# A change to a kernel

A Trainium2 kernel in raw Bass. Each change is traced through the code before it is run; then its result is given, and at the end why.

## The kernel

This version passes the check below. Parts that the changes do not touch are left out, as marked.

~~~python
import concourse.bass as bass
from concourse import mybir
from contextlib import ExitStack
F32 = mybir.dt.float32
ALU = mybir.AluOpType
ACT = mybir.ActivationFunctionType
F16 = mybir.dt.float16
BF16 = mybir.dt.bfloat16
P = 128
TOKENS, FIELDS, EMB, DENSE = 2048, 26, 32, 16
H1, H2, TOP1, TOP2 = 128, 128, 512, 256
TILES = TOKENS // P
TILES_PER_BLOCK = 2
BLOCKS = TILES // TILES_PER_BLOCK
BLOCK = TILES_PER_BLOCK * P
G = P // EMB
STEPS = P // G
# ... lines 18 to 28 stand in the diff
LARGE = FIELDS - NSMALL
PER8, PER10 = 8, 10
SMALL_PARTS = ROWS8 // PER8
assert SMALL_PARTS * PER10 == ROWS10
SMALL_BLOCKS8, SMALL_BLOCKS10 = N8 * PER8, N10 * PER10
SMALL_CHUNKS = SMALL_BLOCKS8 + SMALL_BLOCKS10
SPLITS = 3
LAST_BLOCK = BLOCKS - 1
NA, NB_, NC = 8, 9, 9
# ... lines 38 to 42 left out
WITHIN = WITHIN_BC + NA * (NA + 1) // 2
CROSS = NA * NB_
MIXED = NA + NB_
FIRST = WITHIN + 1
SECOND = CROSS + MIXED
COLS = FIRST + SECOND
ONE = FIELDS
FIELDS1 = FIELDS + 1
# ... lines 51 to 56 stand in the diff
WID_B = FIELDS - B0
ROW_C = ROW_B + NB_ * WID_B
PAIRS = ROW_C + NC * NC
W = PAIRS + 1
GRAM_FIELDS = P // MIXED
# ... lines 62 to 65 left out
FOLDED = 3
UNFOLDED = NC - FOLDED
SHARES = UNFOLDED // FOLDED
FOLD = CROSS // SHARES
# ... lines 70 to 72 left out
DENSE_PAIRS = [(a, b) for a in range(SPLITS) for b in range(SPLITS) if a + b < 2 * SPLITS - 2]
STACK = len(DENSE_PAIRS)
W2_PARTS = (0, 4, 10, 18, FIELDS)
VEC_B1, VEC_B2, VEC_TOP1, VEC_TOP2, VEC_TOP3 = 0, 1, 2, 2 + TOP1 // P, 2 + (TOP1 + TOP2) // P
VECTORS = 2 + (TOP1 + 2 * TOP2) // P
def build(nc, dense, ids, tables, w_top1, w_top2, w1, w2, vectors, ids_small, rows_small, out):
    ctx = ExitStack()
    with ctx:
        def sb(name, shape, dt=F32):
            return ctx.enter_context(nc.sbuf_tensor(name, shape, dt))
        def sem(name):
            return ctx.enter_context(nc.semaphore(name))
        ids_all = sb("ids_all", [P, TILES, FIELDS], mybir.dt.int32)
        rows = [sb(f"rows{i}", [P, FIELDS * EMB]) for i in range(2)]
        raw = sb("raw", [P, STEPS, FIELDS])
        sums_flat = sb("sums", [P, FIELDS1 * W])
# ... lines 89 to 106 stand in the diff
        early = pairs[0].rearrange("p t c -> p (t c)")
        small_rows = early[:, 0:SMALL_CHUNKS * EMB]
        dense_rows = early[:, SMALL_CHUNKS * EMB:SMALL_CHUNKS * EMB + TILES * DENSE].rearrange(
# ... lines 110 to 112 left out
        at = TOKENS // 2
        top1_dense = early[0:DENSE, at:at + TOP1]
        at += TOP1
        top_parts = early[0:DENSE, at:at + SPLITS * TOP1 // 2].bitcast(BF16).rearrange("p (s n) -> p s n", n=TOP1)
        weights1 = sb("weights1", [P, FIELDS1, P])
        gram = sb("gram", [P, BLOCK])
        weights2 = sb("weights2", [P, SLOTS, P])
# ... lines 120 to 133 stand in the diff
        wide1 = late[:, 0:FIELDS1 * FIRST].rearrange("p (j c) -> p j c", c=FIRST)
        wide2 = sb("wide2", [P, SLOTS, ROWS2])
        w1_rows = wide2[:, :, :].rearrange("p c r -> p (c r)")[:, 0:FIELDS * FIELDS]
        w2_t = weights1[:, 0:FIELDS, :]
        dense_t = sb("dense_t", [P, TOKENS], BF16)
        dense_w = sb("dense_w", [P, TOP1], BF16)
        identity_b = sb("identity_b", [P, P], BF16)
        y_now = late[0:1, 8 * BLOCK:9 * BLOCK]
# ... lines 142 to 152 stand in the diff
        diag_cleared = sem("diag_cleared")
        diag_ones = sem("diag_ones")
# ... lines 155 to 160 stand in the diff
        consts_ready = sem("consts_ready")
        pair_w_ready = sem("pair_w_ready")
        pair_w_raw = sem("pair_w_raw")
# ... lines 164 to 166 left out
        wide_ready = sem("wide_ready")
        wide_own = sem("wide_own")
# ... lines 169 to 177 left out
        triples_done = sem("triples_done")
        triples_copied = sem("triples_copied")
# ... lines 180 to 182 left out
        small_split = sem("small_split")
        ids_int_loaded = sem("ids_int_loaded")
        ids_half_ready = sem("ids_half_ready")
# ... lines 186 to 193 stand in the diff
        mlp_copied = sem("mlp_copied")
        y_stored = sem("y_stored")
        dense_jobs = [range(t, t + 4) for t in range(0, TILES, 4)]
        wide1_jobs = [range(j, min(j + 4, FIELDS1)) for j in range(0, FIELDS1, 4)]
        wide2_jobs = [range(j, min(j + 4, SLOTS)) for j in range(0, SLOTS, 4)]
        SUMS_FROM = 0
        DENSE_FROM = SUMS_FROM + FIELDS
# ... lines 201 to 218 stand in the diff
        PIECES = 4
        TENS_BY = (4, 6, 8, 9, 10)
        assert NA // 2 + PIECES == PER8 and TENS_BY[-1] == PER10
        HALF_STEPS = G + 1 + NB_ + NA + PIECES
        def pair_column(l0, d):
            return OFF_A[d] if l0 == A0 else OFF_BC[d] + (NC - d) * (l0 == C0)
        def pair_run(c0, num, row, wid, n, d):
# ... lines 226 to 231 stand in the diff
        def columns_first(q):
            q %= TILES_PER_BLOCK
            return slice(BLOCK + P * q, BLOCK + P * (q + 1))
        def wait_for(eng, semaphore, value):
            if not isinstance(value, int) or value > 0:
                eng.wait_ge(semaphore, value)
        block = ctx.enter_context(nc.Block())
        @block.sync
        def _(sp):
            def load_ids(k):
                sp.dma_start(ids_int[:, :], ids_small[k:k + 1, :].broadcast_to([P, NSMALL * P])
                             ).then_inc(ids_int_loaded, 16)
            def load_w2(n):
                lo, hi = W2_PARTS[n:n + 2]
# ... lines 246 to 252 stand in the diff
            sp.dma_start(small_rows, rows_small).then_inc(small_rows_loaded, 16)
            for n in range(1, len(W2_PARTS) - 1):
                load_w2(n)
# ... lines 256 to 262 stand in the diff
            sp.wait_ge(top_split, 2 * SPLITS - 1)
            for n, (_a, b) in enumerate(DENSE_PAIRS):
                sp.dma_start(dense_w[DENSE * n:DENSE * (n + 1), :], top_parts[:, b, :]).then_inc(dense_w_loaded, 16)
            sp.wait_ge(ids_half_ready, 3)
            load_ids(3)
            def store_y(t):
                sp.wait_ge(mlp_copied, (t + 1) * RESULTS)
                sp.dma_start(out.rearrange("n o -> o n")[:, P * t:P * (t + 1)],
# ... lines 271 to 287 stand in the diff
                if t > 0:
                    store_y(t - 1)
            store_y(TILES - 1)
            sp.wait_ge(y_stored, 16 * TILES)
# ... lines 292 to 310 left out
        def _(dve):
            def set_ones(n):
                for h in (n, n + 1):
                    nc.vector.memset(pairs[h][:, :, WITHIN:FIRST], 1.0).then_inc(ones_ready, 1)
                    nc.vector.memset(pairs[h][:, :, COLS:PADDED], 0.0).then_inc(ones_ready, 1)
# ... lines 316 to 321 stand in the diff
            nc.vector.tensor_copy(identity_b[:, :], identity[:, :]).then_inc(identity_b_ready, 1)
            dve.wait_ge(w1_loaded, 16)
            lm = w1_rows.rearrange("p (l m) -> p l m", m=FIELDS)
# ... lines 325 to 330 left out
            dve.wait_ge(vecs_loaded, 16)
            nc.vector.tensor_copy(pair_w[:, PAIRS:W], vecs[:, VEC_B1:VEC_B1 + 1]).then_inc(pair_w_ready, 1)
            dve.wait_ge(pair_w_raw, 3)
            for l0, n, wid, at in ((A0, NA, FIELDS, 0), (B0, NB_, WID_B, ROW_B), (C0, NC, NC, ROW_C)):
                first = l0 * (FIELDS + 1)
# ... lines 336 to 341 left out
            def step(ins):
                steps[0] += 1
                ins.then_inc(wide_step, 1)
# ... lines 345 to 347 left out
            def add_wide1(groups):
                for second in (False, True):
                    for l0, n, row, wid, others in groups:
                        for c0, num, base, per_l, lo, by in others:
                            for d in range(n - second):
                                e = d + second
                                at = pair_column(l0, e)
                                first = (l0 * W + per_l * e if second else (l0 + e) * W) + base
# ... lines 356 to 379 left out
            def make_wide2():
# ... lines 381 to 410 left out
                nc.vector.tensor_scalar(bias[:, :], vecs[:, VEC_B2:VEC_B2 + 1], float(EMB), None, ALU.mult).then_inc(wide_ready, 1)
# ... lines 412 to 421 left out
            def split_dense():
                dve.wait_ge(dense_loaded, 16)
                at = 0
                for a in range(SPLITS):
                    num = sum(pair[0] == a for pair in DENSE_PAIRS)
# ... lines 427 to 435 left out
            def split_top():
                dve.wait_ge(small_loaded, 16 * SMALL_LOADS)
# ... lines 438 to 444 left out
            def await_ids(i, q, more):
                dve.wait_ge(ids_half_ready, through(i, q, 1, more + 1))
            def find_eight(i, q, more, buf, a, onehots=later_onehots):
                if a == 0 and onehots is later_onehots:
                    wait_for(dve, look_done, through(i, q, 2, 2 * more - 1))
                nc.vector.tensor_scalar(
                    onehots[0][:, a].rearrange("p f n -> p (f n)"), ids_half[buf][:, 0:N8 * P],
                    row_of[0:SMALL_PARTS, a:a + 1], None, ALU.is_equal).then_inc(onehot_ready, 1)
            def find_ten(i, q, more, buf, a, onehots=later_onehots):
                if a == 0 and onehots is later_onehots:
                    wait_for(dve, look_done, through(i, q, 2, 2 * more))
                nc.vector.tensor_scalar(
                    onehots[1][:, a].rearrange("p f n -> p (f n)"), ids_half[buf][:, N8 * P:NSMALL * P],
                    row_of[0:SMALL_PARTS, PER8 + a:PER8 + a + 1], None, ALU.is_equal).then_inc(onehot_ready, 1)
            def find_rows(i, q, more, buf, onehots=later_onehots):
                await_ids(i, q, more)
                for a in range(PER8):
# ... lines 462 to 475 stand in the diff
                nc.vector.transpose(raw[:, :, :].rearrange("p t f -> p f t"),
                                    rows[q % 2][:, :].rearrange("p (f t) -> p f t", t=EMB)
# ... lines 478 to 493 stand in the diff
                    nc.vector.tensor_copy(dst[:, :, FIRST + CROSS:COLS], x[:, :, A0:C0]).then_inc(half_ready, 1)
                    for d in range(NB_):
# ... lines 496 to 509 left out
                    for n in range(PIECES):
                        at = slice(HALF // PIECES * n, HALF // PIECES * (n + 1))
# ... lines 512 to 516 left out
                        if find and h == 0:
                            find_eight(i, q, 2, q % 2, NA // 2 + n)
# ... lines 519 to 526 stand in the diff
            split_small()
            find_rows(0, 1, 0, 1, second_onehots)
# ... lines 529 to 535 stand in the diff
            dve.wait_ge(diag_ones, 2 * G)
            product_tile(0, 0, look=False, find=False)
            make_wide1((C0,))
# ... lines 539 to 545 stand in the diff
            product_tile(LAST_BLOCK, 0, find=False)
            product_tile(LAST_BLOCK, 1, look=False, find=False)
        @block.tensor
        def _(pe):
            pe.wait_ge(identity_ready, 1)
            def take_bank(n):
                if n >= len(ring):
                    pe.wait_ge(ring_emptied, n - len(ring) + 1)
                return ring[n % len(ring)]
            def look_up(i, q, more, group):
                num, per, first = ((N8, PER8, 0), (N10, PER10, SMALL_BLOCKS8))[group]
                pe.wait_ge(onehot_ready, through(i, q, ONEHOTS, more * ONEHOTS + (PER8 if group == 0 else ONEHOTS)))
                wait_for(pe, look_added, through(i, q, 2, 2 * more + group))
                for f in range(num):
# ... lines 560 to 566 stand in the diff
            def look_up_early(k, group):
                num, per, first = ((N8, PER8, 0), (N10, PER10, SMALL_BLOCKS8))[group]
                pe.wait_ge(small_split, 2 * SPLITS - 1)
                pe.wait_ge(onehot_ready, k * ONEHOTS + (PER8 if group == 0 else ONEHOTS))
                for f in range(num):
# ... lines 572 to 578 stand in the diff
                ins.then_inc(look_done, 1)
            pe.wait_ge(pair_w_ready, 4)
# ... lines 581 to 589 left out
            def first_weights_by_feature():
                pe.wait_ge(wide_ready, 1)
                pe.wait_ge(wide_own, OWN_COPIES)
                for n, job in enumerate(wide1_jobs):
                    bank = take_bank(WIDE1_FROM + n)
                    for x, j in enumerate(job):
                        ins = nc.tensor.transpose(bank[0:FIRST, P * x:P * (x + 1)], wide1[:, j, :], identity[:, :])
                    ins.then_inc(ring_filled, 1)
            def second_weights_by_feature():
                pe.wait_ge(wide_ready, 2)
                pe.wait_ge(ring_emptied, WIDE2_FROM)
                for n, job in enumerate(wide2_jobs):
                    bank = take_bank(WIDE2_FROM + n)
                    for x, j in enumerate(job):
                        ins = nc.tensor.transpose(bank[0:ROWS2, P * x:P * (x + 1)], wide2[:, j, :], identity[:, :])
                    ins.then_inc(ring_filled, 1)
                pe.wait_ge(small_loaded, 16 * SMALL_LOADS)
            def dense_by_feature():
                pe.wait_ge(dense_split, 2 * SPLITS - 1)
                pe.wait_ge(identity_b_ready, 1)
                for n, job in enumerate(dense_jobs):
                    pe.wait_ge(ring_emptied, DENSE_FROM + max(n - 1, 0))
                    for x, t in enumerate(job):
                        ins = nc.tensor.matmul(acc_mlp[n % 2][:, P * x:P * (x + 1)],
# ... lines 614 to 638 stand in the diff
                ins.then_inc(triples_done, 1)
# ... lines 640 to 653 stand in the diff
                ins.then_inc(z_done, 1)
            def sum_cross_unfolded():
                cols = columns(-1)
                for c in range(NC):
                    ins = nc.tensor.matmul(acc_z[:, cols], weights2[0:CROSS, c, :], trip2[0:CROSS, c, cols],
                                           start=False, stop=(c == NC - 1))
# ... lines 660 to 666 stand in the diff
                nc.tensor.matmul(acc_z[:, columns_first(q)], weights2[0:GRAM, SLOT_GRAM, :], gram[0:GRAM, cols],
                                 start=False, stop=False)
                nc.tensor.matmul(acc_z[:, columns_first(q)], weights2[0:ALL2, ONE1, :], trip2[0:ALL2, NC, cols],
                                 start=False, stop=True).then_inc(z_done, 1)
            def mlp_result(i, q, r):
                cols = columns(q)
                def copied(n):
                    return through(i, q, RESULTS, n)
                acc = acc_mlp[r % 2]
                if r < RES1:
                    if r == 0:
                        pe.wait_ge(z_copied, through(i, q, 2, 2))
                    wait_for(pe, mlp_copied, copied(max(r - 1, 0)))
                    chunk = slice(P * r, P * (r + 1))
                    nc.tensor.matmul(acc[:, cols], top1[:, 0, chunk], z[:, 0, cols], start=True, stop=False)
                    nc.tensor.matmul(acc[:, cols], top1[:, 1, chunk], z[:, 1, cols], start=False, stop=False)
                    ins = nc.tensor.matmul(acc[:, cols], dense_w[:, chunk],
                                           dense_t[:, bass.ds(through(i, q, P), P)], start=False, stop=True)
                elif r < RES1 + RES2:
                    pe.wait_ge(mlp_copied, copied(RES1))
                    m = r - RES1
                    for k in range(RES1):
                        ins = nc.tensor.matmul(acc[:, cols], top2[:, k, P * m:P * (m + 1)], hid1[:, k, cols],
                                               start=(k == 0), stop=(k == RES1 - 1))
# ... lines 691 to 743 stand in the diff
                for q in range(TILES_PER_BLOCK):
                    tile(i, q)
            for q in range(TILES_PER_BLOCK):
# ... lines 747 to 752 left out
        def _(act):
# ... lines 754 to 756 left out
            def convert_ids(i, q, more):
                buf = (q + more) % 2
                act.wait_ge(ids_int_loaded, through(i, q, 16, 16 * more + 16))
                wait_for(act, onehot_ready, through(i, q, ONEHOTS, ONEHOTS * (more - 1)))
                nc.scalar.copy(ids_half[buf][:, :], ids_int[0:SMALL_PARTS, :]).then_inc(ids_half_ready, 1)
            act.wait_ge(consts_ready, 2)
            for h in range(2):
                nc.scalar.copy(diag[h].rearrange("p t j g -> p (t j g)"),
                               zero_one[:, 0:1].broadcast_to([P, HALF * FIELDS1 * G])).then_inc(diag_cleared, 1)
            act.wait_ge(diag_cleared, 2)
            for h in range(2):
                for g in range(G):
                    lanes = slice(EMB * g, EMB * (g + 1))
                    nc.scalar.copy(diag[h][lanes, :, ONE, g],
                                   zero_one[lanes, 1:2].broadcast_to([EMB, HALF])).then_inc(diag_ones, 1)
# ... lines 772 to 775 left out
            for j in range(FIELDS):
# ... lines 777 to 779 left out
                nc.scalar.copy(sums[:, j, :], bank[:, 0:W]).then_inc(ring_emptied, 1)
# ... lines 781 to 786 left out
            def second_weights_by_feature():
# ... lines 788 to 792 left out
                act.wait_ge(small_loaded, 16 * SMALL_LOADS)
            def dense_by_feature():
                for n in range(len(dense_jobs)):
                    act.wait_ge(ring_filled, DENSE_FROM + n + 1)
                    nc.scalar.copy(dense_t[:, 4 * P * n:4 * P * (n + 1)], acc_mlp[n % 2][:, :]).then_inc(ring_emptied, 1)
# ... lines 798 to 800 left out
            def own_weights(d):
                for l0, n, row, wid in ((A0, NA, 0, FIELDS), (B0, NB_, ROW_B, WID_B), (C0, NC, ROW_C, NC)):
                    if d < n:
                        at = pair_column(l0, d)
# ... lines 805 to 824 stand in the diff
                act.wait_ge(z_done, through(i, q, 2, 1))
                nc.scalar.activation(z[:, 1, cols], acc_z[:, cols], ACT.Identity,
                                     bias=bias[:, 0:1]).then_inc(z_copied, 1)
            def copy_first_sum(i, q):
                cols = columns(q)
                act.wait_ge(z_done, through(i, q, 2, 2))
                nc.scalar.copy(z[:, 0, cols], acc_z[:, columns_first(q)]).then_inc(z_copied, 1)
            def copy_result(i, q, r):
                cols = columns(q)
                act.wait_ge(mlp_done, through(i, q, RESULTS, r + 1))
                if r < RES1:
                    ins = nc.scalar.activation(hid1[:, r, cols], acc_mlp[r % 2][:, cols], ACT.Relu,
                                               bias=bias_top1[:, r:r + 1])
                elif r < RES1 + RES2:
                    m = r - RES1
                    ins = nc.scalar.activation(hid2[:, m, cols], acc_mlp[r % 2][:, cols], ACT.Relu,
                                               bias=bias_top2[:, m:m + 1])
                else:
                    wait_for(act, y_stored, through(i, q, 16))
# ... lines 844 to 860 stand in the diff
            await_sums()
# ... lines 862 to 869 stand in the diff
            copy_second_sum(0, 0)
# ... lines 871 to 882 stand in the diff
            for q in range(TILES_PER_BLOCK):
                tile(LAST_BLOCK, q, look=False)
            copy_second_sum(BLOCKS, -1)
# ... lines 886 to 925 left out
~~~

## The check

Each version is built for the chip and then run in the instruction-level simulator with its race detector on. The run must end, and the outputs must be finite and agree with the reference within bounds. A version can fail by a data race, a semaphore race, a deadlock, NaN or inf, wrong values, a read of memory that it has not written, or a refusal by the build. The simulator fills memory that was never written with NaN and refuses most reads of bytes that still belong to an earlier tile.

## Change 1, to the kernel above

~~~diff
--- before.py
+++ after.py
@@ -18,11 +18,14 @@
 HALF = STEPS // 2
 HALVES = 2 * TILES_PER_BLOCK
 BANK_STEPS = 4
-BANKS_PER_HALF = HALF // BANK_STEPS
-BANKS_PER_TILE = 2 * BANKS_PER_HALF
-BANKS_PER_BLOCK = TILES_PER_BLOCK * BANKS_PER_TILE
+ROUND_STEPS = 2 * BANK_STEPS
+ROUNDS_PER_HALF = HALF // ROUND_STEPS
+ROUNDS_PER_TILE = 2 * ROUNDS_PER_HALF
+DONE = 3
+DONE_PER_TILE = DONE * ROUNDS_PER_TILE
+DONE_PER_BLOCK = TILES_PER_BLOCK * DONE_PER_TILE
 ROWS8, ROWS10 = 1000, 1250
-TABLES8, TABLES10 = (9, 12, 16, 17, 23), (25,)
+TABLES8, TABLES10 = (9, 12, 16, 17, 23), (22, 25)
 ORDER = tuple(f for f in range(FIELDS) if f not in TABLES8 + TABLES10) + TABLES8 + TABLES10
 N8, N10 = len(TABLES8), len(TABLES10)
 NSMALL = N8 + N10
@@ -51,6 +54,7 @@
 KEPT = NC + 1
 STRIP = P // 2
 SECOND_STRIP = STRIP // 2 + 1
+LAST_STRIP = STRIP // 2 + 1
 PADDED = FIRST + STRIP + SECOND_STRIP
 assert FIRST > STRIP and COLS <= PADDED
 ROW_B = NA * FIELDS
@@ -89,18 +93,20 @@
         sums = sums_flat[:, :].rearrange("p (j c) -> p j c", c=W)
         pairs = [sb(f"pairs{i}", [P, HALF, PADDED])[:, :, :] for i in range(2)]
         diag = [sb(f"diag{i}", [P, HALF, FIELDS1, G])[:, :, :, :] for i in range(2)]
-        def onehots_in(flat, at):
-            eight = flat[0:SMALL_PARTS, at:at + SMALL_BLOCKS8 * P // 2].bitcast(BF16).rearrange(
+        WORDS8, WORDS10 = SMALL_BLOCKS8 * P // 2, SMALL_BLOCKS10 * P // 2
+        def onehots_in(flat8, at8, flat10, at10):
+            eight = flat8[0:SMALL_PARTS, at8:at8 + WORDS8].bitcast(BF16).rearrange(
                 "p (a f n) -> p a f n", a=PER8, n=P)
-            at += SMALL_BLOCKS8 * P // 2
-            ten = flat[0:SMALL_PARTS, at:at + SMALL_BLOCKS10 * P // 2].bitcast(BF16).rearrange(
+            ten = flat10[0:SMALL_PARTS, at10:at10 + WORDS10].bitcast(BF16).rearrange(
                 "p (a f n) -> p a f n", a=PER10, n=P)
             return eight, ten
         trip1 = sb("trip1", [P, FIELDS1, BLOCK])
         trip2 = sb("trip2", [P, KEPT, BLOCK])
-        first_onehots = onehots_in(trip1[:, :, :].rearrange("p j n -> p (j n)"), 0)
-        second_onehots = onehots_in(pairs[1].rearrange("p t c -> p (t c)"), 0)
-        later_onehots = onehots_in(sums_flat, 0)
+        late = sb("late", [P, max(FIELDS1 * FIRST, 9 * BLOCK)])
+        flat = trip1[:, :, :].rearrange("p j n -> p (j n)")
+        first_onehots = onehots_in(flat, 0, flat, WORDS8)
+        second_onehots = onehots_in(pairs[1].rearrange("p t c -> p (t c)"), 0, late, 0)
+        later_onehots = onehots_in(sums_flat, 0, sums_flat, WORDS8)
         small_parts = sb("small_parts", [SMALL_PARTS, SMALL_CHUNKS, SPLITS, EMB], BF16)
         ids_int = sb("ids_int", [P, NSMALL * P], mybir.dt.int32)
         ids_half = [sb(f"ids_half{i}", [SMALL_PARTS, NSMALL * P], F16) for i in range(2)]
@@ -120,14 +126,14 @@
         pair_w = sb("pair_w", [P, W])
         identity = sb("identity", [P, P])
         top1 = sb("top1", [P, 2, TOP1])
-        top2 = sb("top2", [P, TOP1 // P, TOP2])
-        vecs = sb("vecs", [P, VECTORS])
+        at = WORDS8 + WORDS10
+        top2 = sums_flat[:, at:at + TOP1 // P * TOP2].rearrange("p (m n) -> p m n", n=TOP2)
+        vecs = sb("vecs", [P, VECTORS + LAST_STRIP])
         bias = sb("bias", [P, 1])
         bias_top1 = vecs[:, VEC_TOP1:VEC_TOP1 + TOP1 // P]
         bias_top2 = vecs[:, VEC_TOP2:VEC_TOP2 + TOP2 // P]
         top3 = vecs[:, VEC_TOP3:VEC_TOP3 + TOP2 // P]
         zero_one = sb("zero_one", [P, 2])
-        late = sb("late", [P, max(FIELDS1 * FIRST, 9 * BLOCK)])
         z = late[:, 0:2 * BLOCK].rearrange("p (m n) -> p m n", n=BLOCK)
         hid1 = late[:, 2 * BLOCK:6 * BLOCK].rearrange("p (m n) -> p m n", n=BLOCK)
         hid2 = late[:, 6 * BLOCK:8 * BLOCK].rearrange("p (m n) -> p m n", n=BLOCK)
@@ -142,11 +148,11 @@
         row_int = sb("row_int", [P, PER8 + PER10], mybir.dt.int32)
         row_of = sb("row_of", [P, PER8 + PER10])
         acc_first = [ctx.enter_context(nc.psum_tensor(f"acc_first{i}", [P, 512], F32)) for i in range(2)]
-        acc_second = [ctx.enter_context(nc.psum_tensor(f"acc_second{i}", [P, 512], F32)) for i in range(2)]
+        acc_second = ctx.enter_context(nc.psum_tensor("acc_second", [P, 512], F32))
         acc_z = ctx.enter_context(nc.psum_tensor("acc_z", [P, 512], F32))
-        acc_look = ctx.enter_context(nc.psum_tensor("acc_look", [P, 512], F32))
+        acc_look = [ctx.enter_context(nc.psum_tensor(f"acc_look{i}", [P, 512], F32)) for i in range(2)]
         acc_mlp = [ctx.enter_context(nc.psum_tensor(f"acc_mlp{i}", [P, 512], F32)) for i in range(2)]
-        ring = [acc_z, acc_look] + acc_mlp
+        ring = [acc_z, acc_look[0]] + acc_mlp
         ids_loaded = sem("ids_loaded")
         w1_loaded = sem("w1_loaded")
         vecs_loaded = sem("vecs_loaded")
@@ -155,6 +161,7 @@
         w2_loaded = [sem(f"w2_loaded{i}") for i in range(len(W2_PARTS) - 1)]
         dense_loaded = sem("dense_loaded")
         small_loaded = sem("small_loaded")
+        top2_loaded = sem("top2_loaded")
         identity_ready = sem("identity_ready")
         identity_ones = sem("identity_ones")
         identity_b_ready = sem("identity_b_ready")
@@ -186,8 +193,8 @@
         onehot_ready = sem("onehot_ready")
         look_done = sem("look_done")
         look_added = sem("look_added")
-        gram_ready = sem("gram_ready")
-        folded = sem("folded")
+        gram_ready = [sem(f"gram_ready{i}") for i in range(TILES_PER_BLOCK)]
+        folded = [sem(f"folded{i}") for i in range(TILES_PER_BLOCK)]
         z_done = sem("z_done")
         z_copied = sem("z_copied")
         mlp_done = sem("mlp_done")
@@ -201,18 +208,16 @@
         WIDE1_FROM = DENSE_FROM + len(dense_jobs)
         WIDE2_FROM = WIDE1_FROM + len(wide1_jobs)
         JOBS = WIDE2_FROM + len(wide2_jobs)
-        SUMS_AFTER = 1
         FIRST_RESULTS = 4
-        EARLY_AFTER = {1: 4, 3: 5, 5: 6}
-        MIDDLE_AFTER, MIDDLE_RESULTS = 4, (0, 1)
-        LAST_RESULTS = (2, 3)
-        SUMS_BY = ((0, 9, 4), (9, 18, 5), (18, FIELDS, 6))
-        EARLY_LOOK8, EARLY_LOOK10 = 6, 2
-        IDS_AFTER = 3
+        EARLY_AFTER = {0: 4, 1: 5, 2: 6}
+        RESULTS_AT_ONCE = 2
+        SUMS_BY = ((0, 6, 2), (6, 11, 3), (11, 16, 4), (16, 21, 5), (21, FIELDS, 6))
+        EARLY_LOOK8 = 1
+        IDS_AFTER = 2
         ONEHOTS = PER8 + PER10
         RES1, RES2 = TOP1 // P, TOP2 // P
         RESULTS = RES1 + RES2 + 1
-        SMALL_LOADS = 3
+        SMALL_LOADS = 2
         LOOK_EARLY = (14, 17)
         IDS_FIRST = 8
         OWN_COPIES = 2 * (NA + NB_ + NC)
@@ -226,6 +231,8 @@
             return sums[:, c0:c0 + num, row + d:row + d + (wid + 1) * (n - d - 1) + 1:wid + 1]
         def through(i, q, each, more=0):
             return i * (TILES_PER_BLOCK * each) + (q * each + more)
+        def own_through(i, q, each):
+            return i * each + (q // TILES_PER_BLOCK + 1) * each
         def columns(q):
             q %= TILES_PER_BLOCK
             return slice(P * q, P * (q + 1))
@@ -246,7 +253,7 @@
                 sp.dma_start(w2_t[:, lo:hi, :], w2[:, lo:hi, :]).then_inc(w2_loaded[n], 16)
             sp.dma_start(ids_all[:, :, :], ids).then_inc(ids_loaded, 16)
             sp.dma_start(w1_rows, w1.rearrange("i l m -> i (l m)")).then_inc(w1_loaded, 16)
-            sp.dma_start(vecs[:, :], vectors).then_inc(vecs_loaded, 16)
+            sp.dma_start(vecs[:, 0:VECTORS], vectors).then_inc(vecs_loaded, 16)
             sp.dma_start(dense_rows, dense).then_inc(dense_loaded, 16)
             load_ids(0)
             load_w2(0)
@@ -256,7 +263,6 @@
             sp.dma_start(top1_dense, w_top1[H1 + H2:H1 + H2 + DENSE, :]).then_inc(small_loaded, 16)
             sp.dma_start(top1[:, :, :], w_top1[0:H1 + H2, :].rearrange("(m p) n -> p m n", p=P)).then_inc(
                 small_loaded, 16)
-            sp.dma_start(top2[:, :, :], w_top2.rearrange("(m p) n -> p m n", p=P)).then_inc(small_loaded, 16)
             for k in (1, 2):
                 sp.wait_ge(ids_half_ready, k)
                 load_ids(k)
@@ -271,17 +277,21 @@
                              y_now[:, columns(t)]).then_inc(y_stored, 16)
             for t in range(TILES):
                 cols = columns(t)
-                sp.wait_ge(triples_copied, 2 * BANKS_PER_TILE * (t + 1))
+                sp.wait_ge(triples_copied, DONE_PER_TILE * (t + 1))
                 for n in range(FOLDED if t < TILES - 1 else 0):
                     for x in range(SHARES):
                         sp.dma_start(trip2[SECOND:FULL, SHARES * n + x, cols],
-                                     trip2[FOLD * x:FOLD * (x + 1), UNFOLDED + n, cols]).then_inc(folded, 16)
+                                     trip2[FOLD * x:FOLD * (x + 1), UNFOLDED + n, cols]).then_inc(folded[t % TILES_PER_BLOCK], 16)
                 for c in range(GRAM_FIELDS):
                     sp.dma_start(gram[MIXED * c:MIXED * (c + 1), cols],
-                                 trip2[CROSS:SECOND, c, cols]).then_inc(gram_ready, 16)
+                                 trip2[CROSS:SECOND, c, cols]).then_inc(gram_ready[t % TILES_PER_BLOCK], 16)
                 for c in range(NC - GRAM_FIELDS):
                     sp.dma_start(trip2[SECOND + MIXED * c:SECOND + MIXED * (c + 1), NC, cols],
-                                 trip2[CROSS:SECOND, GRAM_FIELDS + c, cols]).then_inc(gram_ready, 16)
+                                 trip2[CROSS:SECOND, GRAM_FIELDS + c, cols]).then_inc(gram_ready[t % TILES_PER_BLOCK], 16)
+                if t == 0:
+                    sp.wait_ge(wide_ready, 2)
+                    sp.wait_ge(wide_own, OWN_COPIES)
+                    sp.dma_start(top2, w_top2.rearrange("(m p) n -> p m n", p=P)).then_inc(top2_loaded, 16)
                 if t + 4 <= TILES:
                     sp.wait_ge(ids_half_ready, t + 4)
                     load_ids(t + 4)
@@ -316,6 +326,7 @@
                 dve.wait_ge(ones_ready, 2 * (n + 2))
             for n in range(2):
                 nc.vector.memset(zero_one[:, n:n + 1], float(n)).then_inc(consts_ready, 1)
+            nc.vector.memset(vecs[:, VECTORS:VECTORS + LAST_STRIP], 0.0).then_inc(consts_ready, 1)
             dve.wait_ge(row_int_ready, 2)
             nc.vector.tensor_copy(row_of[:, :], row_int[:, :]).then_inc(row_of_ready, 1)
             dve.wait_ge(identity_ready, 1)
@@ -462,14 +473,14 @@
                     find_eight(i, q, more, buf, a, onehots)
                 for a in range(PER10):
                     find_ten(i, q, more, buf, a, onehots)
-            def add_parts(i, q, more, buf, group, acc=acc_look):
+            def add_parts(i, q, more, buf, group, acc=None):
                 f, num = ((LARGE, N8), (LARGE + N8, N10))[group]
                 dve.wait_ge(look_done, through(i, q, 2, 2 * more + group + 1))
                 nc.vector.tensor_reduce(
                     rows[buf][:, EMB * f:EMB * (f + num)].rearrange("p (f k) -> p f k", k=EMB),
-                    acc[:, 0:num * SPLITS * EMB].rearrange("p (f s k) -> p f k s", s=SPLITS, k=EMB),
+                    (acc_look[group] if acc is None else acc)[:, 0:num * SPLITS * EMB].rearrange("p (f s k) -> p f k s", s=SPLITS, k=EMB),
                     mybir.AxisListType.X, ALU.add).then_inc(look_added, 1)
-            def product_tile(i, q, look=True, find=True, late_look=False):
+            def product_tile(i, q, look=True, find=True):
                 dve.wait_ge(gathered[q], i * (16 * LARGE) + 16 * LARGE)
                 dve.wait_ge(look_added, through(i, q, 2, 2))
                 wait_for(dve, half_ready, i * (HALVES * HALF_STEPS) + 2 * q * HALF_STEPS)
@@ -478,16 +489,15 @@
                                     ).then_inc(raw_ready, 1)
                 dve.wait_ge(raw_ready, i * TILES_PER_BLOCK + (q + 1))
                 dve.sem_inc(rows_free, 1)
-                if look and not late_look:
-                    add_parts(i, q, 1, (q + 1) % 2, 0)
                 for h in range(2):
                     if look and h == 1:
-                        add_parts(i, q, 1, (q + 1) % 2, int(not late_look))
+                        for group in range(2):
+                            add_parts(i, q, 1, (q + 1) % 2, group)
                     x = raw[:, HALF * h:HALF * (h + 1), :]
                     bc = x[:, :, B0:FIELDS].rearrange("p t (s l) -> p t s l", s=2)
                     half = 2 * q + h
                     dst = pairs[half % 2]
-                    wait_for(dve, triples_done, i * (2 * BANKS_PER_BLOCK) + 2 * BANKS_PER_HALF * (half - 1))
+                    wait_for(dve, triples_done, i * DONE_PER_BLOCK + DONE * ROUNDS_PER_HALF * (half - 1))
                     for g in range(G):
                         lanes = slice(EMB * g, EMB * (g + 1))
                         nc.vector.tensor_copy(diag[half % 2][lanes, :, 0:FIELDS, g], x[lanes]).then_inc(half_ready, 1)
@@ -519,8 +529,6 @@
                         if find and h == 1:
                             for a in range(TENS_BY[n], TENS_BY[n + 1]):
                                 find_ten(i, q, 2, q % 2, a)
-                if look and late_look:
-                    add_parts(i, q, 1, (q + 1) % 2, 1)
             split_dense()
             dve.wait_ge(row_of_ready, 1)
             find_rows(0, 0, 0, 0, first_onehots)
@@ -529,7 +537,7 @@
             split_top()
             for k in range(2):
                 for group in range(2):
-                    add_parts(0, k, 0, k, group, (acc_first, acc_second)[group][k])
+                    add_parts(0, k, 0, k, group, (acc_first[k], (acc_second, acc_look[1])[k])[group])
             set_ones(0)
             make_wide1((A0, B0))
             dve.wait_ge(diag_cleared, 2)
@@ -539,7 +547,7 @@
             make_wide2()
             dve.wait_ge(wide_own, OWN_COPIES)
             find_rows(0, 2, 0, 0)
-            product_tile(0, 1, late_look=True)
+            product_tile(0, 1)
             with dve.Fori(1, LAST_BLOCK) as i:
                 for q in range(TILES_PER_BLOCK):
                     product_tile(i, q)
@@ -560,7 +568,7 @@
                     at = SPLITS * EMB * f
                     for a in range(per):
                         ins = nc.tensor.matmul(
-                            acc_look[:, at:at + SPLITS * EMB], later_onehots[group][:, a, f, :],
+                            acc_look[group][:, at:at + SPLITS * EMB], later_onehots[group][:, a, f, :],
                             small_parts[:, first + per * f + a].rearrange("p s k -> p (s k)"),
                             start=(a == 0), stop=(a == per - 1))
                 ins.then_inc(look_done, 1)
@@ -572,7 +580,7 @@
                     at = SPLITS * EMB * f
                     for a in range(per):
                         ins = nc.tensor.matmul(
-                            (acc_first, acc_second)[group][k][:, at:at + SPLITS * EMB],
+                            (acc_first[k], (acc_second, acc_look[1])[k])[group][:, at:at + SPLITS * EMB],
                             (first_onehots, second_onehots)[k][group][:, a, f, :],
                             small_parts[:, first + per * f + a].rearrange("p s k -> p (s k)"),
                             start=(a == 0), stop=(a == per - 1))
@@ -614,25 +622,26 @@
                                                dense_parts[:, t, :, :].rearrange("p s d -> p (s d)"),
                                                identity_b[:, :], start=True, stop=True)
                     ins.then_inc(ring_filled, 1)
-            def triple_banks(i, n):
-                half, s = divmod(n, BANKS_PER_HALF)
+            def triple_round(i, m):
+                half, s = divmod(m, ROUNDS_PER_HALF)
                 if s == 0:
                     pe.wait_ge(half_ready, i * (HALVES * HALF_STEPS) + HALF_STEPS * (half + 1))
-                wait_for(pe, triples_copied, i * (2 * BANKS_PER_BLOCK) + 2 * (n - 1) - 1)
-                for x in range(BANK_STEPS):
-                    t = BANK_STEPS * s + x
-                    for lo, hi in ((0, STRIP), (STRIP, FIRST)):
-                        ins = nc.tensor.matmul(
-                            acc_first[n % 2][lo:hi, FIELDS1 * G * x:FIELDS1 * G * (x + 1)],
-                            pairs[half % 2][:, t, lo:hi],
-                            diag[half % 2][:, t, :, :].rearrange("p j g -> p (j g)"), start=True, stop=True)
-                ins.then_inc(triples_done, 1)
-                wait_for(pe, triples_copied, i * (2 * BANKS_PER_BLOCK) + 2 * (n - 1))
-                for x in range(BANK_STEPS):
-                    t = BANK_STEPS * s + x
+                for b in range(2):
+                    wait_for(pe, triples_copied, i * DONE_PER_BLOCK + (DONE * (m - 1) + b + 1))
+                    for x in range(BANK_STEPS):
+                        t = ROUND_STEPS * s + BANK_STEPS * b + x
+                        for lo, hi in ((0, STRIP), (STRIP, FIRST)):
+                            ins = nc.tensor.matmul(
+                                acc_first[b][lo:hi, FIELDS1 * G * x:FIELDS1 * G * (x + 1)],
+                                pairs[half % 2][:, t, lo:hi],
+                                diag[half % 2][:, t, :, :].rearrange("p j g -> p (j g)"), start=True, stop=True)
+                    ins.then_inc(triples_done, 1)
+                wait_for(pe, triples_copied, i * DONE_PER_BLOCK + DONE * m)
+                for x in range(ROUND_STEPS):
+                    t = ROUND_STEPS * s + x
                     for lo, hi in ((0, STRIP), (STRIP, PADDED - FIRST)):
                         ins = nc.tensor.matmul(
-                            acc_second[n % 2][lo:hi, KEPT * G * x:KEPT * G * (x + 1)],
+                            acc_second[lo:hi, KEPT * G * x:KEPT * G * (x + 1)],
                             pairs[half % 2][:, t, FIRST + lo:FIRST + hi],
                             diag[half % 2][:, t, FIELDS1 - KEPT:FIELDS1, :].rearrange("p j g -> p (j g)"),
                             start=True, stop=True)
@@ -640,14 +649,14 @@
             def sum_triples(i, q, lo, hi):
                 cols = columns(q)
                 if lo == 0:
-                    pe.wait_ge(triples_copied, through(i, q + 1, 2 * BANKS_PER_TILE))
+                    pe.wait_ge(triples_copied, through(i, q + 1, DONE_PER_TILE))
                     wait_for(pe, z_copied, through(i, q, 2))
                 for j in range(lo, hi):
                     nc.tensor.matmul(acc_z[:, cols], weights1[0:FIRST, j, :], trip1[0:FIRST, j, cols],
                                      start=(j == 0), stop=False)
             def sum_cross(i, q):
                 cols = columns(q)
-                pe.wait_ge(folded, through(i, q + 1, 16 * FOLDED * SHARES))
+                pe.wait_ge(folded[q % TILES_PER_BLOCK], own_through(i, q, 16 * FOLDED * SHARES))
                 for c in range(UNFOLDED):
                     ins = nc.tensor.matmul(acc_z[:, cols], weights2[0:FULL, c, :], trip2[0:FULL, c, cols],
                                            start=False, stop=(c == UNFOLDED - 1))
@@ -660,7 +669,7 @@
                 ins.then_inc(z_done, 1)
             def sum_pairs(i, q):
                 cols = columns(q)
-                pe.wait_ge(gram_ready, through(i, q + 1, 16 * NC))
+                pe.wait_ge(gram_ready[q % TILES_PER_BLOCK], own_through(i, q, 16 * NC))
                 pe.wait_ge(z_copied, through(i, q, 2, 1))
                 nc.tensor.matmul(acc_z[:, columns_first(q)], weights1[0:FIRST, ONE, :], trip1[0:FIRST, ONE, cols],
                                  start=True, stop=False)
@@ -691,53 +700,52 @@
                 else:
                     pe.wait_ge(mlp_copied, copied(RES1 + RES2))
                     for k in range(RES2):
-                        ins = nc.tensor.matmul(acc[0:1, cols], top3[:, k:k + 1], hid2[:, k, cols],
+                        ins = nc.tensor.matmul(acc[0:LAST_STRIP, cols],
+                                               vecs[:, VEC_TOP3 + k:VEC_TOP3 + k + LAST_STRIP], hid2[:, k, cols],
                                                start=(k == 0), stop=(k == RES2 - 1))
                 ins.then_inc(mlp_done, 1)
             def tile(i, q, look=True):
-                for n in range(BANKS_PER_TILE):
-                    triple_banks(i, BANKS_PER_TILE * q + n)
-                    if n == SUMS_AFTER:
-                        sum_cross(i, q - 1)
-                        if look:
-                            look_up(i, q, 2, 0)
-                        sum_pairs(i, q - 1)
-                    if n == MIDDLE_AFTER:
-                        for r in MIDDLE_RESULTS:
-                            mlp_result(i, q - 1, r)
-                for r in LAST_RESULTS:
-                    mlp_result(i, q - 1, r)
+                for m in range(ROUNDS_PER_TILE):
+                    triple_round(i, ROUNDS_PER_TILE * q + m)
+                if look:
+                    look_up(i, q, 2, 0)
+                sum_cross(i, q - 1)
+                sum_pairs(i, q - 1)
                 if look:
                     look_up(i, q, 2, 1)
+                for r in range(RESULTS_AT_ONCE):
+                    mlp_result(i, q - 1, r)
                 for lo, hi, r in SUMS_BY:
                     sum_triples(i, q, lo, hi)
                     mlp_result(i, q - 1, r)
             def first_tile():
-                for n in range(BANKS_PER_TILE):
-                    triple_banks(0, n)
+                for m in range(ROUNDS_PER_TILE):
+                    triple_round(0, m)
                 first_weights_by_feature()
                 pe.wait_ge(ring_emptied, WIDE2_FROM)
                 sum_triples(0, 0, 0, FIELDS)
                 second_weights_by_feature()
                 pe.wait_ge(ring_emptied, JOBS)
                 look_up(0, 2, 0, 0)
+                look_up(0, 2, 0, 1)
                 sum_cross(0, 0)
                 sum_pairs(0, 0)
                 pe.wait_ge(dense_w_loaded, 16 * STACK)
                 for r in range(FIRST_RESULTS):
                     mlp_result(0, 0, r)
             def second_tile():
-                for n in range(BANKS_PER_TILE):
-                    triple_banks(0, BANKS_PER_TILE + n)
-                    if n == EARLY_LOOK10:
-                        look_up(0, 2, 0, 1)
-                    if n in EARLY_AFTER:
-                        mlp_result(0, 0, EARLY_AFTER[n])
-                    if n == EARLY_LOOK8:
+                for m in range(ROUNDS_PER_TILE):
+                    triple_round(0, ROUNDS_PER_TILE + m)
+                    if m == EARLY_LOOK8:
                         look_up(0, 3, 0, 0)
+                    if m == min(EARLY_AFTER):
+                        pe.wait_ge(top2_loaded, 16)
+                    if m in EARLY_AFTER:
+                        mlp_result(0, 0, EARLY_AFTER[m])
                 sum_triples(0, 1, 0, FIELDS)
                 look_up(0, 3, 0, 1)
             dense_by_feature()
+            pe.wait_ge(consts_ready, 3)
             first_tile()
             second_tile()
             with pe.Fori(1, LAST_BLOCK) as i:
@@ -805,20 +813,23 @@
                         for c0, num in ((l0, n), (ONE, 1)):
                             nc.scalar.copy(wide1[:, c0:c0 + num, at:at + n - d],
                                            pair_run(c0, num, row, wid, n, d)).then_inc(wide_own, 1)
-            def copy_triples(i, n):
-                q, first = divmod(n, BANKS_PER_TILE)
+            def copy_triples(i, m):
+                q, first = divmod(m, ROUNDS_PER_TILE)
                 if first == 0:
                     wait_for(act, z_done, through(i, q, 2, -2))
-                act.wait_ge(triples_done, i * (2 * BANKS_PER_BLOCK) + (2 * n + 1))
-                tokens = slice(BANK_STEPS * G * n, BANK_STEPS * G * (n + 1))
+                from_token = ROUND_STEPS * G * m
+                for b in range(2):
+                    act.wait_ge(triples_done, i * DONE_PER_BLOCK + (DONE * m + b + 1))
+                    at = from_token + BANK_STEPS * G * b
+                    nc.scalar.copy(
+                        trip1[0:FIRST, :, at:at + BANK_STEPS * G].rearrange("p j (t g) -> p t j g", g=G),
+                        acc_first[b][0:FIRST, 0:BANK_STEPS * FIELDS1 * G].rearrange(
+                            "p (t j g) -> p t j g", j=FIELDS1, g=G)).then_inc(triples_copied, 1)
+                act.wait_ge(triples_done, i * DONE_PER_BLOCK + DONE * (m + 1))
                 nc.scalar.copy(
-                    trip1[0:FIRST, :, tokens].rearrange("p j (t g) -> p t j g", g=G),
-                    acc_first[n % 2][0:FIRST, 0:BANK_STEPS * FIELDS1 * G].rearrange(
-                        "p (t j g) -> p t j g", j=FIELDS1, g=G)).then_inc(triples_copied, 1)
-                act.wait_ge(triples_done, i * (2 * BANKS_PER_BLOCK) + (2 * n + 2))
-                nc.scalar.copy(
-                    trip2[0:SECOND, :, tokens].rearrange("p j (t g) -> p t j g", g=G),
-                    acc_second[n % 2][0:SECOND, 0:BANK_STEPS * KEPT * G].rearrange(
+                    trip2[0:SECOND, :, from_token:from_token + ROUND_STEPS * G].rearrange(
+                        "p j (t g) -> p t j g", g=G),
+                    acc_second[0:SECOND, 0:ROUND_STEPS * KEPT * G].rearrange(
                         "p (t j g) -> p t j g", j=KEPT, g=G)).then_inc(triples_copied, 1)
             def copy_second_sum(i, q):
                 cols = columns(q)
@@ -844,17 +855,13 @@
                     ins = nc.scalar.copy(y_now[:, cols], acc_mlp[r % 2][0:1, cols])
                 ins.then_inc(mlp_copied, 1)
             def tile(i, q, look=True):
-                for n in range(BANKS_PER_TILE):
-                    if look and n == IDS_AFTER:
+                for m in range(ROUNDS_PER_TILE):
+                    if look and m == IDS_AFTER:
                         convert_ids(i, q, 3)
-                    copy_triples(i, BANKS_PER_TILE * q + n)
-                    if n == SUMS_AFTER:
-                        copy_second_sum(i, q - 1)
-                        copy_first_sum(i, q - 1)
-                    if n == MIDDLE_AFTER:
-                        for r in MIDDLE_RESULTS:
-                            copy_result(i, q - 1, r)
-                for r in range(len(MIDDLE_RESULTS), RESULTS):
+                    copy_triples(i, ROUNDS_PER_TILE * q + m)
+                copy_second_sum(i, q - 1)
+                copy_first_sum(i, q - 1)
+                for r in range(RESULTS):
                     copy_result(i, q - 1, r)
             dense_by_feature()
             convert_ids(0, 2, 0)
@@ -862,8 +869,8 @@
             for d in range(NB_):
                 own_weights(d)
             act.wait_ge(dense_w_loaded, 16 * STACK)
-            for n in range(BANKS_PER_TILE):
-                copy_triples(0, n)
+            for m in range(ROUNDS_PER_TILE):
+                copy_triples(0, m)
             convert_ids(0, 3, 0)
             first_weights_by_feature()
             second_weights_by_feature()
@@ -871,12 +878,12 @@
             copy_first_sum(0, 0)
             for r in range(FIRST_RESULTS):
                 copy_result(0, 0, r)
-            for n in range(BANKS_PER_TILE):
-                if n == IDS_AFTER:
+            for m in range(ROUNDS_PER_TILE):
+                if m == IDS_AFTER:
                     convert_ids(0, 4, 0)
-                copy_triples(0, BANKS_PER_TILE + n)
-                if n in EARLY_AFTER:
-                    copy_result(0, 0, EARLY_AFTER[n])
+                copy_triples(0, ROUNDS_PER_TILE + m)
+                if m in EARLY_AFTER:
+                    copy_result(0, 0, EARLY_AFTER[m])
             with act.Fori(1, LAST_BLOCK) as i:
                 for q in range(TILES_PER_BLOCK):
                     tile(i, q)
~~~

### Trace

1. Hunks in order.
- Constants: rounds of 8 steps, DONE=3; N10 becomes 2.
- LAST_STRIP=33.
- One-hot layout: the second set's tens go to `late`.
- `top2` moves into `sums_flat`; `vecs` gets 33 more columns.
- PSUM: one `acc_second`, two `acc_look`.
- Semaphores: `top2_loaded`; `gram_ready` and `folded` per parity.
- Schedule constants, SMALL_LOADS=2, `own_through`.
- SP: the `vecs` slice, the `top2` load moved to t==0, per-parity increments.
- DVE: tail memset, `add_parts`, `product_tile`.
- PE: `look_up`, `triple_round`, sums, last result, tile order.
- ACT: `copy_triples`, tile order.

2. Numbers: G=4, HALF=16, ROUNDS_PER_HALF=2, ROUNDS_PER_TILE=4, DONE_PER_TILE=12, DONE_PER_BLOCK=24. The uses give FIRST=127, SECOND=89, KEPT=10, PADDED=224, W=452. SMALL_CHUNKS=40+20=60, NSMALL=7, LARGE=19.

3. Do the regions fit? `pairs[1]` has 16*224=3584 words. WORDS8=2560 fits, while WORDS10=1280 on top would not, so it sits in `late` (3429 words). `small_rows` plus `dense_rows` take 1920+256=2176 words of `pairs[0]`. `sums_flat` has 27*452=12204, and `top2` takes 3840 to 4864, past the later one-hots. SBUF: `small_parts` +1920 B, ids about +1024 B, `vecs` +132 B, `top2` -4096 B; the total shrinks. PSUM: 2+1+1+2+2=8 banks.

4. Bank widths: `acc_first` 27*4*4=432 and `acc_second` 10*4*8=320 columns, each at most 512. Lookups take 5*96=480 and 2*96=192. The strips cover pairs columns up to FIRST+97=224.

5. Who else uses `late` around the second tens? DVE writes them in `find_rows(0, 1, 0, 1, second_onehots)`, and PE reads them in `look_up_early(1, 1)`. DVE's `make_wide1` comes after `add_parts(0, 1, ...)`, which waits `look_done` 4. ACT's `own_weights` also writes `wide1`, after `await_sums()`. LOOK_EARLY=(14,17) suggests that the lookups stand inside the 26 sum jobs, so later `ring_filled` counts follow them on PE, whose matmuls complete in order. The loop itself and `await_sums` are left out, as is any early clear of `wide1`. Nothing printed contradicts the order.

6. Early PSUM: k=0 uses `acc_first[0]`, `acc_second`; k=1 uses `acc_first[1]`, `acc_look[1]`. PE and DVE index the same tuples. `acc_look[1]` is outside `ring`. The first triples wait `half_ready`, which DVE raises after these adds.

7. `top2` against reads of `sums`: SP waits `wide_ready` 2 and `wide_own` OWN_COPIES before the DMA. PE's `second_weights_by_feature` uses the same count 2 for a finished `wide2`, so the reads that built it lie behind it. The first reader is result 4: at m==0 PE waits `top2_loaded` 16 before `mlp_result(0, 0, 4)`. `min(EARLY_AFTER)` is 0, so the wait precedes it. SMALL_LOADS=2 matches the two remaining loads on `small_loaded`.

8. Triple waits. For m=0, i=0 they are -2, -1 and 0, all skipped. m=1: `acc_first[0]` waits 1, `acc_first[1]` waits 2, `acc_second` waits 3. ACT copies in that order, raising 1, 2, 3. At i=1, m=0 they are 22, 23, 24, the last round of block 0. For m=7 of a block, 24i+19, +20, +21 are right. ACT waits `triples_done` 3m+1, 3m+2, 3m+3. DVE reuses `pairs` at 24i+6(half-1): half 2 waits 6, the end of half 0; half 3 waits 12.

9. Tokens: `from_token` is 32m, so m=7 ends at 256. Before overwriting a parity, ACT waits `z_done` 2T-2, which is tile T-2 fully summed. That also covers the fold and gram DMAs, for PE waited on their semaphores before those sums.

10. Parity counts: `own_through(i,-1,each)` is i*each on semaphore 1; tiles 1,3,...,2i-1 are i tiles. `own_through(0,0)` gives one unit on semaphore 0, and (i,0) gives i+1. At BLOCKS,-1 it gives 8 gram units. Each tile but the last gives 6 fold DMAs, and each tile gives 9 gram DMAs, matching 16*3*2 and 16*NC. Could T+2 feed T's wait? SP's T+2 needs `triples_copied`, which ACT raises only after z_done of T. No.

11. Lookup cycle? `look_up(0,2,0,1)` stands in `first_tile` and waits `look_added` 5, which is group 0 of tile 2, added in `product_tile(0, 1)` at h==1. DVE gets there needing `triples_done` 6 (already 12 issued), ids 4, and `look_done` 5 for the eights of tile 3; PE has issued that one. DVE adds group 0, PE does group 1, DVE's second add meets `look_done` 6. `find_ten` for tile 3 follows, also at 6. The chain advances.

12. Second tile: `look_up(0,3,0,0)` after m=1 waits `onehot_ready` 62 and `look_added` 6, neither needing PE's m=2. At its end `look_up(0,3,0,1)` waits 7, added in tile 2 at h==1; there half 4 waits `triples_done` 18, met.

13. Middle tile T: group 0 of T+2 waits `look_added` 2T+4, given by `product_tile(T)` at h==1. Group 1 waits 2T+5, given in tile T+1 at h==1. Before it DVE needs ids T+4, from ACT's `convert_ids` at m==2 of tile T, which needs `load_ids(T+3)` in SP's iteration T-1. SP there had to finish `store_y(T-3)`, done in tile T-2. No cycle. T=13 looks up tile 15; tiles 14 and 15 look up nothing, and DVE's `product_tile(LAST_BLOCK, 0, find=False)` adds tile 15.

14. SP at t=0 waits `wide_ready` 2 after issuing tile 0's gram DMAs. `make_wide2` follows `product_tile(0, 0)` on DVE and ACT's own copies precede its triples, so it is released before PE needs `top2`.

15. Accumulation in `acc_z`: `sum_cross(T-1)` adds before `sum_pairs` sets start in the bank; then `sum_triples(T)` begins with start after z_copied 2T. Its five slices 0-6-11-16-21-26 interleave with results in other banks only. In `first_tile` the `wide2` jobs start at ring index 37, so 37, 38, 39 miss `acc_z`; WIDE2_FROM is unchanged.

16. Results: in tile T PE issues r=0,1, then 2..6 with the slices, and ACT copies 0..6. r=6 waits 6 copies, so `acc_mlp[0]` is free after r=4. The first tile's 4, 5, 6 sit at m=0, 1, 2 on both engines.

17. Last operand: columns VEC_TOP3+k to +33, at most 8+1+33=42 of 43. Columns 10 to 42 are memset with `consts_ready` 3, on which PE waits before `first_tile`. Row 0 uses top3 column k, and ACT reads only row 0. ACT's wait for 2 is met by the two `zero_one` memsets, in order on DVE.

18. Table 22 must have at most 1250 rows; the table sizes and host packing are left out.

19. Weighing: no count or bank fails. The riskiest new access is the tens one-hots in `late` beneath `wide1`, closed for DVE by the `look_done` wait in `add_parts`, and for ACT by `await_sums()` as far as printed. Next is `top2` in `sums_flat`, closed by `sp.wait_ge(wide_ready, 2)` with `wide_own`. The forecast is a pass, with a race in `late` as the main residue.

Verdict before the run: it passes the check (chance of passing: 80 in 100).

### Result

The version passed the check. It also gave the right result on a Trainium2 chip.

## Why change 1 passed

A near version failed with a semaphore race:

~~~text
SemaphoreRace: PE (I-3072) waits for semaphore $145 folded >= 192, which can be met by SP (I-101) (incremented it to 112), SP (I-102) (incremented it to 128), SP (I-103) (incremented it to 144), SP (I-104) (incremented it to 160), SP (I-105) (incremented it to 176), SP (I-106) (incremented it to 192) and also by SP (I-102) (incremented it to 128), SP (I-103) (incremented it to 144), SP (I-104) (incremented it to 160), SP (I-105) (incremented it to 176), SP (I-106) (incremented it to 192), SP (I-121) (incremented it to 208): on hardware the wait may pass after either.
~~~

From that version to this one:

~~~diff
--- before.py
+++ after.py
@@ -194,6 +194,6 @@
         look_done = sem("look_done")
         look_added = sem("look_added")
-        gram_ready = sem("gram_ready")
-        folded = sem("folded")
+        gram_ready = [sem(f"gram_ready{i}") for i in range(TILES_PER_BLOCK)]
+        folded = [sem(f"folded{i}") for i in range(TILES_PER_BLOCK)]
         z_done = sem("z_done")
         z_copied = sem("z_copied")
@@ -232,4 +232,6 @@
         def through(i, q, each, more=0):
             return i * (TILES_PER_BLOCK * each) + (q * each + more)
+        def own_through(i, q, each):
+            return i * each + (q // TILES_PER_BLOCK + 1) * each
         def columns(q):
             q %= TILES_PER_BLOCK
@@ -280,11 +282,11 @@
                     for x in range(SHARES):
                         sp.dma_start(trip2[SECOND:FULL, SHARES * n + x, cols],
-                                     trip2[FOLD * x:FOLD * (x + 1), UNFOLDED + n, cols]).then_inc(folded, 16)
+                                     trip2[FOLD * x:FOLD * (x + 1), UNFOLDED + n, cols]).then_inc(folded[t % TILES_PER_BLOCK], 16)
                 for c in range(GRAM_FIELDS):
                     sp.dma_start(gram[MIXED * c:MIXED * (c + 1), cols],
-                                 trip2[CROSS:SECOND, c, cols]).then_inc(gram_ready, 16)
+                                 trip2[CROSS:SECOND, c, cols]).then_inc(gram_ready[t % TILES_PER_BLOCK], 16)
                 for c in range(NC - GRAM_FIELDS):
                     sp.dma_start(trip2[SECOND + MIXED * c:SECOND + MIXED * (c + 1), NC, cols],
-                                 trip2[CROSS:SECOND, GRAM_FIELDS + c, cols]).then_inc(gram_ready, 16)
+                                 trip2[CROSS:SECOND, GRAM_FIELDS + c, cols]).then_inc(gram_ready[t % TILES_PER_BLOCK], 16)
                 if t == 0:
                     sp.wait_ge(wide_ready, 2)
@@ -655,5 +657,5 @@
             def sum_cross(i, q):
                 cols = columns(q)
-                pe.wait_ge(folded, through(i, q + 1, 16 * FOLDED * SHARES))
+                pe.wait_ge(folded[q % TILES_PER_BLOCK], own_through(i, q, 16 * FOLDED * SHARES))
                 for c in range(UNFOLDED):
                     ins = nc.tensor.matmul(acc_z[:, cols], weights2[0:FULL, c, :], trip2[0:FULL, c, cols],
@@ -668,5 +670,5 @@
             def sum_pairs(i, q):
                 cols = columns(q)
-                pe.wait_ge(gram_ready, through(i, q + 1, 16 * NC))
+                pe.wait_ge(gram_ready[q % TILES_PER_BLOCK], own_through(i, q, 16 * NC))
                 pe.wait_ge(z_copied, through(i, q, 2, 1))
                 nc.tensor.matmul(acc_z[:, columns_first(q)], weights1[0:FIRST, ONE, :], trip1[0:FIRST, ONE, cols],
~~~

The easiest place to break is `sum_cross(i, q - 1)`, which `tile` now runs after all four rounds of tile T. By then ACT can have raised `triples_copied` through tile T, so SP can issue tile T's folds before PE has waited for those of tile T-1.

The near version counted both on one `folded`. Its `folded >= 192` asks for two batches of 6 × 16 = 96, tile 0's and tile 1's. The message shows it met by I-101 to I-106, or by I-102 to I-106 plus I-121, which is likely tile 2's first fold. The wait could therefore pass with I-101 unfinished. The rule comes from the message. The Trainium skill's DMA page says the same of two DMAs in flight on one semaphore, so the chip hazard is real. `gram_ready` had the same shape; no message for it was run.

Here `folded[t % TILES_PER_BLOCK]` and `own_through` part neighbouring tiles. Tile 3's folds share tile 1's semaphore, but SP needs `triples_copied` 48 first. ACT's first copy of tile 3 waits `z_done` 4, which follows PE's wait for tile 1's folds.

The earlier passing kernel ran `sum_cross(i, q - 1)` after `n == SUMS_AFTER`, 1, before later banks of tile T existed, so one count sufficed.

The trace in hindsight. The forecast was right. Step 10 decided it: it asked whether tile T+2 could feed tile T's wait and closed that with `triples_copied` behind `z_done` of T, using step 9's 2T-2. It did not say that tile T+1's DMAs can now overlap the wait, which is why the split is needed. Step 5 leaned on left-out lines for `await_sums` and the `LOOK_EARLY` loop, step 15 on the unprinted `SLOTS` for jobs 37 to 39, and step 18 on table sizes. The pass settles those doubts for the simulator: no race in `late` was reported and table 22's values agreed. The correct chip run supports the values there.

To carry over. When a consumer's wait on a DMA semaphore is moved later in a pipeline, check whether the next tile's DMAs can now be issued before that wait and before the DMAs it counts have completed; if so, one cure is to order their issue behind that wait or behind the increments that it counts, and another is to give them another semaphore, with its reuse ordered behind the earlier wait or behind the increments that it counted.
